# A change to a kernel

A Trainium2 kernel in Tile for eight cores. Each change is traced through the code before it is run; then its result is given, and at the end why.

## The inputs

From the reference program:

~~~python
kernel_name = 'mk_adaln_d1_jaxref_r4_ba4b26'
~~~

The reference program's inputs, by name, type and shape, before any split over the cores:

~~~text
L0_attn_inputs: bfloat16 [8, 1024, 256]
L0_attn_w_in: bfloat16 [768, 256]
L0_attn_w_out: bfloat16 [256, 256]
L0_attn_b_out: bfloat16 [256]
L0_ffn_W_r: bfloat16 [256, 256]
L0_ffn_W_k: bfloat16 [256, 256]
L0_ffn_W_v: bfloat16 [256, 256]
L0_ffn_mu_r: bfloat16 [256]
L0_ffn_mu_k: bfloat16 [256]
L0_c: bfloat16 [8, 256]
L0_wmod: bfloat16 [256, 1536]
~~~

## The kernel

This version passes the check below.

~~~python
import concourse.bass as bass
import concourse.tile as tile
from concourse import mybir
from concourse.libnrt import ArmIdentity, get_dma_mask_from_physical, logical_to_physical_core_id
BF = mybir.dt.bfloat16
F32 = mybir.dt.float32
ALU = mybir.AluOpType
ACT = mybir.ActivationFunctionType
AX = ("core_a", "core_b", "hbm")
NB = 8
H, HD = 16, 16
EPS = 1e-5
def input_shard_spec():
    return {"L0_attn_inputs": (AX, None, None), "L0_c": (AX, None)}
def _target(arm):
    base = arm.logical - arm.logical % 8
    phys = logical_to_physical_core_id(base)
    return phys, ArmIdentity(phys, n=128).pa
def kernel(tc, ins, outs):
    nc = tc.nc
    x_d, w_in_d, w_out_d, b_out_d = (ins[k] for k in ("L0_attn_inputs", "L0_attn_w_in", "L0_attn_w_out", "L0_attn_b_out"))
    wr_d, wk_d, wv_d = ins["L0_ffn_W_r"], ins["L0_ffn_W_k"], ins["L0_ffn_W_v"]
    mur_d, muk_d, c_d, wmod_d = ins["L0_ffn_mu_r"], ins["L0_ffn_mu_k"], ins["L0_c"], ins["L0_wmod"]
    out_d = outs[0]
    RING = 2
    DVE_RATE, PE_RATE = 0.9, 0.32
    ACCS = 1
    LAG = 4
    import contextlib
    with contextlib.ExitStack() as st:
        cst = st.enter_context(tc.sbuf_pool(name="cst", bufs=1))
        wk = st.enter_context(tc.sbuf_pool(name="wk", bufs=8))
        pp = st.enter_context(tc.sbuf_pool(name="pp", bufs=LAG + 4))
        ps_s = st.enter_context(tc.psum_pool(name="ps_s", bufs=RING))
        ps_a = st.enter_context(tc.psum_pool(name="ps_a", bufs=ACCS))
        ps_m = st.enter_context(tc.psum_pool(name="ps_m", bufs=8 - ACCS - 2 * RING))
        st.enter_context(tc.manual_schedule())
        xs = cst.tile([128, NB, 256], BF, name="xs")
        xv = x_d[0, :, :].rearrange("(b p) d -> p b d", p=128)
        win = cst.tile([128, 6, 256], BF, name="win")
        wiv = w_in_d[:, :].rearrange("(k p) d -> p k d", p=128)
        wmod = cst.tile([128, 2, 1536], BF, name="wmod")
        wmv = wmod_d[:, :].rearrange("(k p) e -> p k e", p=128)
        ccol = cst.tile([128, 2], BF, name="ccol")
        bcol = cst.tile([128, 2], BF, name="bcol")
        mur = cst.tile([128, 2], BF, name="mur")
        muk = cst.tile([128, 2], BF, name="muk")
        wout = cst.tile([128, 2, 256], BF, name="wout")
        wr = cst.tile([128, 2, 256], BF, name="wr")
        wkk = cst.tile([128, 2, 256], BF, name="wkk")
        wv = cst.tile([128, 2, 256], BF, name="wv")
        nc.sync.dma_start(out=xs[:, 0:2, :], in_=xv[:, 0:2, :])
        nc.scalar.dma_start(out=ccol[:], in_=c_d[0, :].rearrange("(k p) -> p k", p=128))
        nc.sync.dma_start(out=win[:, 0:4, :], in_=wiv[:, 0:4, :])
        nc.sync.dma_start(out=wmod[:, :, 0:512], in_=wmv[:, :, 0:512])
        nc.sync.dma_start(out=win[:, 4:6, :], in_=wiv[:, 4:6, :])
        nc.sync.dma_start(out=xs[:, 2:4, :], in_=xv[:, 2:4, :])
        nc.sync.dma_start(out=wmod[:, :, 512:1536], in_=wmv[:, :, 512:1536])
        for t, d in ((bcol, b_out_d), (mur, mur_d), (muk, muk_d)):
            nc.sync.dma_start(out=t[:], in_=d[:].rearrange("(k p) -> p k", p=128))
        for t, d in ((wout, w_out_d), (wr, wr_d), (wkk, wk_d), (wv, wv_d)):
            nc.sync.dma_start(out=t[:], in_=d[:, :].rearrange("(k p) d -> p k d", p=128))
        nc.sync.dma_start(out=xs[:, 4:8, :], in_=xv[:, 4:8, :])
        onesb = cst.tile([128, 512], BF, name="onesb")
        nc.vector.memset(onesb[:], 1.0)
        ident = cst.tile([128, 128], BF, name="ident")
        nc.gpsimd.affine_select(out=ident[:], in_=onesb[:, 0:128], compare_op=ALU.is_equal, fill=0.0, base=0,
                                pattern=[[-1, 128]], channel_multiplier=1)
        neghalf = cst.tile([128, 4], F32, name="neghalf")
        nc.gpsimd.memset(neghalf[:], -0.5)
        hm8 = cst.tile([128, 8], F32, name="hm8")
        nc.gpsimd.memset(hm8[:], 0.25)
        nc.gpsimd.affine_select(out=hm8[:], in_=hm8[:], compare_op=ALU.is_ge, fill=0.0, base=0,
                                pattern=[[-16, 8]], channel_multiplier=1)
        nc.gpsimd.affine_select(out=hm8[:], in_=hm8[:], compare_op=ALU.is_ge, fill=0.0, base=15,
                                pattern=[[16, 8]], channel_multiplier=-1)
        hm = cst.tile([128, 4], F32, name="hm")
        nc.vector.tensor_tensor(out=hm[:], in0=hm8[:, 0:4], in1=hm8[:, 4:8], op=ALU.add)
        KT = cst.tile([128, 2, 1024], BF, name="KT")
        QM = cst.tile([128, 2, 2, 4, 128], BF, name="QM")
        QM8 = cst.tile([128, NB - 2, 2, 8, 128], BF, name="QM8")
        V = cst.tile([128, NB, H, HD + 1], BF, name="V")
        h2T = cst.tile([128, 2, 1026], BF, name="h2T")
        xb = cst.tile([128, NB, 256], BF, name="xb")
        y = cst.tile([128, NB, 256], BF, name="y")
        rec = cst.tile([128, NB, H], F32, name="rec")
        recv = cst.tile([128, 8, NB, 256], BF, name="recv")
        def warm(out, n):
            nc.tensor.matmul(out, lhsT=onesb[:, 0:128], rhs=onesb[:, 0:n], start=True, stop=True, skip_group_check=True)
        wu = ps_s.tile([128, 512], F32, name="wu", tag="S")
        for _ in range(6):
            warm(wu[:], 512)
        sil = cst.tile([128, 2, 2], BF, name="sil")
        def mod_col(out, m):
            for k in range(2):
                for s in range(2):
                    nc.tensor.matmul(out, lhsT=wmod[:, k, m * 128:(m + 1) * 128], rhs=sil[:, k, s:s + 1],
                                     start=(k + s == 0), stop=(k + s == 2))
        modT = cst.tile([128, 12], F32, name="modT")
        winT = cst.tile([128, 2, 768], BF, name="winT")
        def ln_stats(src, name):
            st6 = wk.tile([128, 6], F32, name=name + "st", tag=name + "st")
            nc.vector.bn_stats(out=st6[:], in_=src)
            mv = wk.tile([128, 2], F32, name=name + "mv", tag=name + "mv")
            nc.vector.bn_aggr(out=mv[:], in_=st6[:])
            ve = wk.tile([128, 1], F32, name=name + "ve", tag=name + "ve")
            nc.vector.tensor_scalar(out=ve[:], in0=mv[:, 1:2], scalar1=EPS, scalar2=None, op0=ALU.add)
            rs = wk.tile([128, 1], F32, name=name + "rs", tag=name + "rs")
            nc.gpsimd.tensor_tensor(out=rs[:], in0=ve[:], in1=neghalf[:, 0:1], op=ALU.pow)
            return mv[:, 0:1], rs[:]
        mv1 = cst.tile([128, NB, 2], F32, name="mv1")
        ve1 = cst.tile([128, NB], F32, name="ve1")
        rs1 = cst.tile([128, NB], F32, name="rs1")
        def ln1_moments(i):
            st6 = wk.tile([128, 6], F32, name="l1st", tag="l1st")
            nc.vector.bn_stats(out=st6[:], in_=xs[:, i, :])
            nc.vector.bn_aggr(out=mv1[:, i, :], in_=st6[:])
        def ln1_rstd(lo, hi):
            nc.vector.tensor_scalar(out=ve1[:, lo:hi], in0=mv1[:, lo:hi, 1], scalar1=EPS, scalar2=None, op0=ALU.add)
            nc.gpsimd.tensor_tensor(out=rs1[:, lo:hi], in0=ve1[:, lo:hi], in1=neghalf[:, 0:hi - lo], op=ALU.pow)
        def ln_apply(src, mv, rs, name):
            xn = wk.tile([128, 256], BF, name=name + "xn", tag=name + "xn")
            nc.vector.tensor_scalar(out=xn[:], in0=src, scalar1=mv, scalar2=rs, op0=ALU.subtract, op1=ALU.mult)
            return xn
        def to_T(xn, dst, sc, bi, name, act=False):
            pts = [ps_m.tile([128, 2, 128], BF, name=name, tag="m") for _ in range(2 if act else 1)] * (1 if act else 2)
            for k in range(2):
                nc.tensor.transpose(pts[k][:, k, :], xn[:, k * 128:(k + 1) * 128], ident[:])
            for k in range(2):
                if act and k == 0:
                    nc.scalar.activation(out=dst(k), in_=pts[k][:, k, :], func=ACT.Identity, scale=sc[:, k:k + 1], bias=bi[:, k:k + 1])
                else:
                    nc.vector.tensor_scalar(out=dst(k), in0=pts[k][:, k, :], scalar1=sc[:, k:k + 1], scalar2=bi[:, k:k + 1],
                                            op0=ALU.mult, op1=ALU.add)
        def prep(b, early=False):
            xn = []
            for i in (b, b + 1):
                xn.append(ln_apply(xs[:, i, :], mv1[:, i, 0:1], rs1[:, i:i + 1], "l1"))
                if not early and i == b:
                    yield 1, 0.26, 0
            yield 2, 0.64, 0.26
            hT = wk.tile([128, 2, 2, 128], BF, name="hT", tag="hT")
            pts = [ps_m.tile([128, 2, 2, 128], BF, name="phT", tag="m") for _ in range(2 if early else 1)] * (1 if early else 2)
            for k in range(2):
                for i in range(2):
                    nc.tensor.transpose(pts[k][:, k, i, :], xn[i][:, k * 128:(k + 1) * 128], ident[:])
            for k in range(2):
                sc, bi = modT[:, 2 + k:3 + k], modT[:, k:k + 1]
                if early and k == 0:
                    nc.scalar.activation(out=hT[:, k], in_=pts[k][:, k], func=ACT.Identity, scale=sc, bias=bi)
                else:
                    nc.vector.tensor_scalar(out=hT[:, k], in0=pts[k][:, k], scalar1=sc, scalar2=bi, op0=ALU.mult, op1=ALU.add)
            if early:
                yield
            else:
                yield 2, 0, 0.26
            tok = slice(b * 128, (b + 2) * 128)
            qk = []
            for s in range(2):
                pk = ps_m.tile([128, 2, 256], F32, name="pqk", tag="m")
                qk.append(pk)
                for g in range(2):
                    if not early and s + g:
                        yield 1, 0.6 * g, 0.26
                    for k in range(2):
                        nc.tensor.matmul(pk[:, g, :], lhsT=winT[:, k, s * 256 + g * 128:s * 256 + (g + 1) * 128],
                                         rhs=hT[:, k].rearrange("p b q -> p (b q)"), start=(k == 0), stop=(k == 1))
                if s == 0:
                    qT = wk.tile([128, 2, 256], BF, name="qT", tag="qT")
                    nc.vector.tensor_copy(out=qT[:], in_=pk[:])
                elif early:
                    nc.scalar.activation(out=KT[:, :, tok], in_=pk[:], func=ACT.Copy)
                else:
                    nc.vector.tensor_copy(out=KT[:, :, tok], in_=pk[:])
            q4 = qT[:].rearrange("p g (b q) -> p b g q", b=2)
            if early:
                nc.scalar.activation(out=QM[:, b:b + 2, :, 3, :], in_=q4, func=ACT.Copy, scale=hm[:, 3:4])
                for e in range(3):
                    nc.vector.tensor_scalar(out=QM[:, b:b + 2, :, e, :], in0=q4, scalar1=hm[:, e:e + 1], scalar2=None, op0=ALU.mult)
            else:
                for e in range(8):
                    if e % 2 == 0:
                        yield 1, 0.52, 0
                    nc.vector.tensor_scalar(out=QM8[:, b - 2:b, :, e, :], in0=q4, scalar1=hm8[:, e:e + 1], scalar2=None, op0=ALU.mult)
            yield 1, 0, 0.26
            pv = ps_m.tile([128, 2, 256], F32, name="pv", tag="m")
            for i in range(2):
                for k in range(2):
                    nc.tensor.matmul(pv[:, i, :], lhsT=hT[:, k, i, :], rhs=winT[:, k, 512:768], start=(k == 0), stop=(k == 1))
                if i == 0 and not early:
                    yield 1, 0.6, 0.26
            nc.vector.tensor_copy(out=V[:, b:b + 2, :, 0:HD], in_=pv[:].rearrange("p b (h d) -> p b h d", h=H))
        def ln1_late():
            for i in range(4, NB):
                ln1_moments(i)
                yield 1, 0.45, 0
            ln1_rstd(4, NB)
            yield 3, 0, 0
        W = {}
        gates = cst.tile([128, 4], F32, name="gates")
        mus = cst.tile([128, 8], F32, name="mus")
        bbc = cst.tile([128, 256], BF, name="bbc")
        def weights2():
            pm = ps_m.tile([128, 8], F32, name="pmod", tag="m")
            for m in range(4, 12):
                mod_col(pm[:, m - 4:m - 3], m)
                if m in (5, 7, 9):
                    yield 1, 0.07 * (m == 9), 0.2
            nc.vector.tensor_copy(out=modT[:, 4:12], in_=pm[:])
            yield 2, 0.85, 0
            nc.vector.tensor_scalar(out=modT[:, 8:10], in0=modT[:, 8:10], scalar1=1.0, scalar2=None, op0=ALU.add)
            sgs, abs_ = [], []
            for o, m, f in ((0, 4, 1.0), (2, 10, 0.5)):
                sg = cst.tile([128, 2], F32, name=f"sg{o}")
                nc.vector.tensor_scalar(out=sg[:], in0=modT[:, m:m + 2], scalar1=0.0, scalar2=2.0 * f, op0=ALU.is_ge, op1=ALU.mult)
                ab = cst.tile([128, 2], F32, name=f"ab{o}")
                nc.vector.tensor_scalar(out=ab[:], in0=modT[:, m:m + 2], scalar1=-1.0, scalar2=0.25, op0=ALU.mult, op1=ALU.max)
                sgs.append(sg), abs_.append(ab)
            for o, m, f in ((0, 4, 1.0), (2, 10, 0.5)):
                nc.vector.tensor_tensor(out=abs_[o // 2][:], in0=modT[:, m:m + 2], in1=abs_[o // 2][:], op=ALU.max)
            for o, m in ((0, mur), (4, muk)):
                nc.vector.tensor_copy(out=mus[:, o:o + 2], in_=m[:])
                nc.vector.tensor_scalar(out=mus[:, o + 2:o + 4], in0=m[:], scalar1=-1.0, scalar2=1.0, op0=ALU.mult, op1=ALU.add)
            for o, m, f in ((0, 4, 1.0), (2, 10, 0.5)):
                nc.vector.scalar_tensor_tensor(out=gates[:, o:o + 2], in0=sgs[o // 2][:], scalar=-f, in1=abs_[o // 2][:], op0=ALU.add, op1=ALU.mult)
            yield 1, 0.45, 0
            bg = cst.tile([128, 2], F32, name="bg")
            nc.vector.tensor_tensor(out=bg[:], in0=bcol[:], in1=gates[:, 0:2], op=ALU.mult)
            bls = []
            for k in range(2):
                bl = cst.tile([128, 128], BF, name=f"bl{k}")
                nc.vector.tensor_scalar(out=bl[:], in0=onesb[:, 0:128], scalar1=bg[:, k:k + 1], scalar2=None, op0=ALU.mult)
                bls.append(bl)
            yield 2, 0.33, 0.13
            pb = ps_m.tile([128, 256], F32, name="pb", tag="m")
            for k in range(2):
                nc.tensor.matmul(pb[:, k * 128:(k + 1) * 128], lhsT=bls[k][:], rhs=ident[:], start=True, stop=True)
            nc.vector.tensor_copy(out=bbc[:], in_=pb[:])
            yield 1, 0.4, 0
            def tr(src, name):
                pt = ps_m.tile([128, 2, 256], BF, name=name, tag="m")
                for k in range(2):
                    for e in range(2):
                        nc.tensor.transpose(pt[:, k, e * 128:(e + 1) * 128], src[:, e, k * 128:(k + 1) * 128], ident[:])
                return pt
            for src, o, name in ((wout, 0, "woT"), (wv, 2, "wvT")):
                g = cst.tile([128, 2, 256], BF, name=name + "g")
                for e in range(2):
                    nc.vector.tensor_scalar(out=g[:, e, :], in0=src[:, e, :], scalar1=gates[:, o + e:o + e + 1], scalar2=None, op0=ALU.mult)
                yield 1, 0.33, 0.26
                pt = tr(g, name + "p")
                t = cst.tile([128, 2, 256], BF, name=name)
                nc.vector.tensor_copy(out=t[:], in_=pt[:])
                W[name] = t
                yield 1, 0.4, 0
            for src, o, name in ((wkk, 4, "wkT"), (wr, 0, "wrT")):
                pt = tr(src, name + "p")
                W[name] = [cst.tile([128, 2, 256], BF, name=f"{name}{s}") for s in range(2)]
                for s in range(2):
                    for k in range(2):
                        nc.vector.tensor_scalar(out=W[name][s][:, k, :], in0=pt[:, k, :], scalar1=mus[:, o + 2 * s + k:o + 2 * s + k + 1], scalar2=None, op0=ALU.mult)
                yield 1, 1.03, 0.26
        A = {}
        def normalise(i, acc):
            nc.vector.reciprocal(out=rec[:, i, :], in_=acc[:, :, HD])
            A[i] = cst.tile([128, H, HD], BF, name=f"A{i}")
            nc.vector.tensor_tensor(out=A[i][:], in0=acc[:, :, 0:HD], in1=rec[:, i, :].unsqueeze(2).to_broadcast([128, H, HD]), op=ALU.mult)
        def post(i, tail=False):
            gap = 2 if i < 6 else 1
            pt = ps_m.tile([128, 2, 128], BF, name="paT", tag="m")
            Af = A[i][:].rearrange("p h d -> p (h d)")
            for k in range(2):
                nc.tensor.transpose(pt[:, k, :], Af[:, k * 128:(k + 1) * 128], ident[:])
            aT = wk.tile([128, 2, 128], BF, name="aT", tag="aT")
            nc.vector.tensor_copy(out=aT[:], in_=pt[:])
            for b in ([0, 1] if i == 0 else [i + 1] if i + 1 < NB else []):
                nc.gpsimd.tensor_tensor(out=xb[:, b, :], in0=xs[:, b, :], in1=bbc[:], op=ALU.add)
            yield gap, 0.34, 0.26
            po = ps_m.tile([128, 256], F32, name="po", tag="m")
            for k in range(2):
                nc.tensor.matmul(po[:], lhsT=aT[:, k, :], rhs=W["woT"][:, k, :], start=(k == 0), stop=(k == 1))
            x1 = wk.tile([128, 256], BF, name="x1", tag="x1")
            nc.vector.tensor_tensor(out=x1[:], in0=po[:], in1=xb[:, i, :], op=ALU.add)
            if not tail:
                yield 1, 0.5, 0
            stats = ln_stats(x1[:], "l2")
            yield 2, 0.26, 0
            xn = ln_apply(x1[:], *stats, "l2")
            yield gap, 0.5, 0.13
            o = 2 + i * 128
            to_T(xn, lambda k: h2T[:, k, o:o + 128], modT[:, 8:10], modT[:, 6:8], "ph2T", act=tail)
            pk = ps_m.tile([128, 2, 128], F32, name="pfk", tag="m")
            kr = wk.tile([128, 2, 128], BF, name="kr", tag="kr")
            k2 = wk.tile([128, 2, 128], BF, name="k2", tag="k2")
            for d in range(2):
                yield 1 if d else gap, 0.34 * d, 0.26
                n = 0
                for s in range(2):
                    for k in range(2):
                        nc.tensor.matmul(pk[:, d, :], lhsT=W["wkT"][s][:, k, d * 128:(d + 1) * 128], rhs=h2T[:, k, o - s:o - s + 128], start=(n == 0), stop=(n == 3))
                        n += 1
            nc.vector.tensor_scalar(out=kr[:], in0=pk[:], scalar1=0.0, scalar2=None, op0=ALU.max)
            nc.vector.tensor_tensor(out=k2[:], in0=kr[:], in1=kr[:], op=ALU.mult)
            pr = ps_m.tile([128, 256], F32, name="pfr", tag="m")
            n = 0
            for s in range(2):
                yield 1, 0, 0.26
                for k in range(2):
                    nc.tensor.matmul(pr[:], lhsT=h2T[:, k, o - s:o - s + 128], rhs=W["wrT"][s][:, k, :], start=(n == 0), stop=(n == 3))
                    n += 1
            t = wk.tile([128, 256], BF, name="t", tag="t")
            nc.scalar.activation(out=t[:], in_=pr[:], func=ACT.Tanh, scale=0.5)
            yield gap, 0.34, 0.26
            pv = ps_m.tile([128, 256], F32, name="pfv", tag="m")
            for d in range(2):
                nc.tensor.matmul(pv[:], lhsT=k2[:, d, :], rhs=W["wvT"][:, d, :], start=(d == 0), stop=(d == 1))
            u = wk.tile([128, 256], BF, name="u", tag="u")
            nc.vector.scalar_tensor_tensor(out=u[:], in0=t[:], scalar=1.0, in1=pv[:], op0=ALU.add, op1=ALU.mult)
            nc.vector.tensor_tensor(out=y[:, i, :], in0=x1[:], in1=u[:], op=ALU.add)
        ov = out_d[:, :, :].rearrange("r (b p) d -> p r b d", p=128)
        with tc.collective(replica_groups=[list(range(8))], shared_outs=[recv[:]], sems=NB) as cc:
            def send(i):
                for arm in tc.SwitchCoreId([mybir.EngineType.Pool, mybir.EngineType.SP], n=128):
                    phys, pa = _target(arm)
                    r = arm.logical % 8
                    if r:
                        cc.remote_dma(recv[:, r, i, :], y[:, i, :], remote_sem=cc.sems[i], pid=pa.pnc, routing_id=pa.rid,
                                      dma_engine_mask=get_dma_mask_from_physical(int(arm), phys))
                    else:
                        if i == 0:
                            cc.wait_entry_barrier(synchronizes=[recv[:]])
                        tot = 0
                        for q in range(int(arm) // 8 * 8, int(arm) // 8 * 8 + 8):
                            if q != int(arm):
                                tot += bin(get_dma_mask_from_physical(q, int(arm))).count("1")
                        cc.wait_inc(cc.sems[i], tot, acquire=[recv[:, 1:8, i, :]])
                        nc.sync.dma_start(out=ov[:, 0, i, :], in_=y[:, i, :])
                        nc.sync.dma_start(out=ov[:, 1:8, i, :], in_=recv[:, 1:8, i, :])
            units = [(i, j, g) for i in range(NB) for j in [i] + list(range(i)) for g in range(2)]
            N = len(units)
            first_of = {i: min(n for n, x in enumerate(units) if x[0] == i) for i in range(NB)}
            last_of = {i: max(n for n, x in enumerate(units) if x[0] == i) for i in range(NB)}
            acc = {}
            pend = {}
            def scores(n, whole=False):
                i, j, g = units[n]
                S = ps_s.tile([128, 2, 4, 128], F32, name="S", tag="S")
                for t in range(2):
                    b = 64 * t
                    if i < 2:
                        nc.tensor.matmul(S[:, t], lhsT=KT[b:b + 64, g, j * 128:(j + 1) * 128], rhs=QM[b:b + 64, i, g],
                                         start=True, stop=True, tile_position=(b, 0))
                    elif whole:
                        nc.tensor.matmul(S[:, t], lhsT=KT[:, g, j * 128:(j + 1) * 128], rhs=QM8[:, i - 2, g, 4 * t:4 * t + 4],
                                         start=True, stop=True)
                    else:
                        nc.tensor.matmul(S[:, t], lhsT=KT[b:b + 64, g, j * 128:(j + 1) * 128], rhs=QM8[b:b + 64, i - 2, g, 4 * t:4 * t + 4],
                                         start=True, stop=True, tile_position=(b, 0))
                P = pp.tile([128, 8, 128], BF, name="P", tag="P")
                nc.scalar.activation(out=P[:], in_=S[:].rearrange("p t e q -> p (t e) q"), func=ACT.Exp)
                if j == i:
                    nc.gpsimd.affine_select(out=P[:], in_=P[:], compare_op=ALU.is_ge, fill=0.0, base=0,
                                            pattern=[[0, 8], [1, 128]], channel_multiplier=-1)
                pend[n] = P
            def values(n):
                i, j, g = units[n]
                P = pend.pop(n)
                if n == first_of[i]:
                    acc[i] = ps_a.tile([128, H, HD + 1], F32, name="acc", tag="acc")
                for e in range(8):
                    h = g * 8 + e
                    nc.tensor.matmul(acc[i][:, h, :], lhsT=P[:, e, :], rhs=V[:, j, h, :],
                                     start=(n == first_of[i] and e == 0), stop=(n == last_of[i] and e == 7), skip_group_check=True)
                if n == last_of[i]:
                    normalise(i, acc.pop(i))
            ln1_moments(0)
            ln1_moments(1)
            ln1_rstd(0, 2)
            th = cst.tile([128, 2], F32, name="th")
            nc.scalar.activation(out=th[:], in_=ccol[:], func=ACT.Tanh, scale=0.5)
            ch = cst.tile([128, 2], F32, name="ch")
            nc.vector.tensor_scalar(out=ch[:], in0=ccol[:], scalar1=0.5, scalar2=None, op0=ALU.mult)
            silf = cst.tile([128, 2], F32, name="silf")
            nc.vector.scalar_tensor_tensor(out=silf[:], in0=th[:], scalar=1.0, in1=ch[:], op0=ALU.add, op1=ALU.mult)
            nc.vector.tensor_copy(out=sil[:, :, 0], in_=silf[:])
            nc.vector.tensor_tensor(out=sil[:, :, 1], in0=silf[:], in1=sil[:, :, 0], op=ALU.subtract)
            nc.gpsimd.memset(V[:, :, :, HD:HD + 1], 1.0)
            nc.gpsimd.memset(h2T[:, :, 0:2], 0.0)
            pT = ps_s.tile([128, 4, 256], BF, name="pwT", tag="S")
            for e in range(4):
                for k in range(2):
                    nc.tensor.transpose(pT[:, e, k * 128:(k + 1) * 128], win[:, e, k * 128:(k + 1) * 128], ident[:])
            nc.scalar.activation(out=winT[:, :, 0:256].rearrange("p k (e f) -> p e k f", e=2),
                                 in_=pT[:, 0:2, :].rearrange("p e (k f) -> p e k f", k=2), func=ACT.Copy)
            wu = ps_s.tile([128, 512], F32, name="wu", tag="S")
            p01 = prep(0, True)
            next(p01)
            nc.vector.tensor_copy(out=winT[:, :, 256:512].rearrange("p k (e f) -> p e k f", e=2),
                                  in_=pT[:, 2:4, :].rearrange("p e (k f) -> p e k f", k=2))
            pm = ps_m.tile([128, 4], F32, name="pmod", tag="m")
            for m in range(4):
                mod_col(pm[:, m:m + 1], m)
            nc.vector.tensor_copy(out=modT[:, 0:2], in_=pm[:, 0:2])
            nc.vector.tensor_scalar(out=modT[:, 2:4], in0=pm[:, 2:4], scalar1=1.0, scalar2=None, op0=ALU.add)
            next(p01)
            ln1_moments(2)
            ln1_moments(3)
            ln1_rstd(2, 4)
            next(p01)
            pT2 = ps_m.tile([128, 2, 256], BF, name="pwT2", tag="m")
            for e in range(2):
                for k in range(2):
                    nc.tensor.transpose(pT2[:, e, k * 128:(k + 1) * 128], win[:, 4 + e, k * 128:(k + 1) * 128], ident[:])
            scores(0)
            scores(1)
            nc.vector.tensor_copy(out=winT[:, :, 512:768].rearrange("p k (e f) -> p e k f", e=2),
                                  in_=pT2[:].rearrange("p e (k f) -> p e k f", k=2))
            p23 = prep(2)
            next(p23)
            next(p23)
            for _ in p01:
                pass
            class Side:
                def __init__(self, name, gen, at, dve=0.3, pe=0.0):
                    self.name, self.gen, self.at, self.dve, self.pe = name, gen, at, dve, pe
            side = []
            done = {"p0"}
            sends = []
            credit = [1.2, 0.6]
            pe_used = [0]
            todo, hold = [], [0]
            def advance(x, now):
                credit[0] -= x.dve
                credit[1] -= x.pe
                pe_used[0] += x.pe
                try:
                    w, x.dve, x.pe = next(x.gen)
                    x.at = now + w
                except StopIteration:
                    side.remove(x)
                    done.add(x.name)
                    if x.name[0] == "o":
                        sends.append((now + 3, int(x.name[1:])))
            def step(now):
                for x in list(side):
                    if x.at <= now and (x.name[0] != "o" or "w" in done) and (x.name[0] != "p" or x.name == "p2" or "l" in done) and (x.name == "p4" or credit[0] > 0 and (x.pe == 0 or credit[1] > 0)):
                        advance(x, now)
            def flush_sends(now):
                for x in list(sends):
                    if x[0] <= now:
                        send(x[1])
                        sends.remove(x)
            for name, gen, at in (("l", ln1_late(), 3), ("p4", prep(4), 8), ("w", weights2(), 8), ("p6", prep(6), 24)):
                side.append(Side(name, gen, at))
            n = 2
            while n < N + LAG:
                fast = n < 14 or n > 46
                credit[0] = min(credit[0] + (1.3 if fast else DVE_RATE), 1.3)
                credit[1] = min(credit[1] + (0.6 if fast else PE_RATE), 0.6)
                for _ in range({2: 1, 3: 2, 4: 3, 5: 3, 6: 2, 7: 2}.get(n, 0)):
                    next(p23, None)
                if n < N:
                    i = units[n][0]
                    while i > 3 and f"p{i // 2 * 2}" not in done:
                        advance([x for x in side if x.name == f"p{i // 2 * 2}"][0], n)
                if n >= LAG:
                    todo.append(n - LAG)
                if n == N + LAG - 1:
                    hold[0] = 0
                if hold[0] > 0:
                    hold[0] -= 1
                else:
                    for _ in range(2 if n < N else 9):
                        if not todo or hold[0] > 0:
                            break
                        m = todo.pop(0)
                        values(m)
                        if m == last_of[units[m][0]]:
                            credit[0] -= 0.5
                            side.append(Side(f"o{units[m][0]}", post(units[m][0], units[m][0] == NB - 1), n + 1, 0.2, 0.13))
                            hold[0] = 1
                pe_used[0] = 0
                step(n)
                if n < N:
                    scores(n, pe_used[0] < 0.2)
                flush_sends(n)
                n += 1
            while side or sends:
                credit[:] = 9.0, 9.0
                step(n)
                flush_sends(n)
                n += 1
~~~

## The check

Each version is built for the chip and then run in the instruction-level simulator with its race detector on. The run must end, and the outputs must be finite and agree with the reference within bounds. A version can fail by a data race, a semaphore race, a deadlock, NaN or inf, wrong values, a read of memory that it has not written, or a refusal by the build. The simulator fills memory that was never written with NaN and refuses most reads of bytes that still belong to an earlier tile. Tile gives a tile its slot at its first write; tiles of one tag take their slots in the order in which the code first writes them, while other ready work may be reordered; a deadlock over slots is found when the kernel is built. The race detector takes semaphore waits and drains, with what follows from them, as order. Queue order serves between TensorE's matmuls and transposes, except in the row-tile case below; on another engine it does not order a compute instruction's write after an earlier compute instruction's read, whatever the distance. It also counts as data races, when nothing orders them, two engines on one PSUM bank and 32-partition quadrant, reads included; two matmuls from different row tiles of one tiling mode into one bank and quadrant; and two Pool instructions in which different Q7 cores both read or both write the same 16 partitions, the cores being counted from each operand's start partition. A wait on an engine's compute instruction covers its earlier compute instructions. Most reads of SBUF or PSUM bytes last written under another tensor's name are refused, padding included.

## Change 1, to the kernel above

~~~diff
--- before.py
+++ after.py
@@ -85,6 +85,9 @@
         y = cst.tile([128, NB, 256], BF, name="y")
         rec = cst.tile([128, NB, H], F32, name="rec")
         recv = cst.tile([128, 8, NB, 256], BF, name="recv")
+        flag = cst.tile([1, 16], F32, name="flag")
+        flags = cst.tile([1, 8, 16], F32, name="flags")
+        flagi = cst.tile([1, 1], mybir.dt.int32, name="flagi")
         def warm(out, n):
             nc.tensor.matmul(out, lhsT=onesb[:, 0:128], rhs=onesb[:, 0:n], start=True, stop=True, skip_group_check=True)
         wu = ps_s.tile([128, 512], F32, name="wu", tag="S")
@@ -263,7 +266,7 @@
         A = {}
         def normalise(i, acc):
             nc.vector.reciprocal(out=rec[:, i, :], in_=acc[:, :, HD])
-            A[i] = cst.tile([128, H, HD], BF, name=f"A{i}")
+            A[i] = wk.tile([128, H, HD], BF, name="A", tag="A")
             nc.vector.tensor_tensor(out=A[i][:], in0=acc[:, :, 0:HD], in1=rec[:, i, :].unsqueeze(2).to_broadcast([128, H, HD]), op=ALU.mult)
         def post(i, tail=False):
             gap = 2 if i < 6 else 1
@@ -318,8 +321,8 @@
             nc.vector.scalar_tensor_tensor(out=u[:], in0=t[:], scalar=1.0, in1=pv[:], op0=ALU.add, op1=ALU.mult)
             nc.vector.tensor_tensor(out=y[:, i, :], in0=x1[:], in1=u[:], op=ALU.add)
         ov = out_d[:, :, :].rearrange("r (b p) d -> p r b d", p=128)
-        with tc.collective(replica_groups=[list(range(8))], shared_outs=[recv[:]], sems=NB) as cc:
-            def send(i):
+        with tc.collective(replica_groups=[list(range(8))], shared_outs=[recv[:], flags[:]], sems=NB + 1) as cc:
+            def send(i, cc=cc):
                 for arm in tc.SwitchCoreId([mybir.EngineType.Pool, mybir.EngineType.SP], n=128):
                     phys, pa = _target(arm)
                     r = arm.logical % 8
@@ -336,6 +339,24 @@
                         cc.wait_inc(cc.sems[i], tot, acquire=[recv[:, 1:8, i, :]])
                         nc.sync.dma_start(out=ov[:, 0, i, :], in_=y[:, i, :])
                         nc.sync.dma_start(out=ov[:, 1:8, i, :], in_=recv[:, 1:8, i, :])
+            ext = cst.tile([128, 4], F32, name="ext")
+            def extremes(part):
+                r = rec[:, 0:NB - 1, :] if part == 0 else rec[:, NB - 1, :]
+                r = r.rearrange("p b h -> p (b h)") if part == 0 else r
+                nc.vector.tensor_reduce(out=ext[:, part:part + 1], in_=r, op=ALU.max, axis=mybir.AxisListType.X)
+                nc.vector.tensor_reduce(out=ext[:, 2 + part:3 + part], in_=r, op=ALU.min, axis=mybir.AxisListType.X)
+            def tell():
+                extremes(1)
+                low = wk.tile([128, 2], F32, name="low", tag="low")
+                nc.vector.tensor_scalar(out=low[:], in0=ext[:, 2:4], scalar1=1e-25, scalar2=None, op0=ALU.is_lt)
+                bad = wk.tile([128, 2], BF, name="bad", tag="bad")
+                nc.vector.scalar_tensor_tensor(out=bad[:], in0=ext[:, 0:2], scalar=1e25, in1=low[:], op0=ALU.is_gt, op1=ALU.add)
+                yield 1, 0.1, 0.1
+                pf = ps_m.tile([1, 16], F32, name="pflag", tag="m")
+                for k in range(2):
+                    nc.tensor.matmul(pf[:], lhsT=bad[:, k:k + 1], rhs=onesb[:, 0:16], start=(k == 0), stop=(k == 1))
+                nc.vector.tensor_copy(out=flag[:], in_=pf[:])
+                cc.remote_dma_broadcast_einops(flags[:], flag[:], remote_sem=cc.sems[NB], repeat="R p f -> S p R f")
             units = [(i, j, g) for i in range(NB) for j in [i] + list(range(i)) for g in range(2)]
             N = len(units)
             first_of = {i: min(n for n, x in enumerate(units) if x[0] == i) for i in range(NB)}
@@ -465,6 +486,8 @@
                         advance([x for x in side if x.name == f"p{i // 2 * 2}"][0], n)
                 if n >= LAG:
                     todo.append(n - LAG)
+                if n == N - 6:
+                    extremes(0)
                 if n == N + LAG - 1:
                     hold[0] = 0
                 if hold[0] > 0:
@@ -477,6 +500,8 @@
                         values(m)
                         if m == last_of[units[m][0]]:
                             credit[0] -= 0.5
+                            if units[m][0] == NB - 1:
+                                side.append(Side("t", tell(), n, 0.2, 0.13))
                             side.append(Side(f"o{units[m][0]}", post(units[m][0], units[m][0] == NB - 1), n + 1, 0.2, 0.13))
                             hold[0] = 1
                 pe_used[0] = 0
@@ -490,3 +515,66 @@
                 step(n)
                 flush_sends(n)
                 n += 1
+            cc.wait_inc(cc.sems[NB], 16, acquire=[flags[:]])
+        worst = wk.tile([1, 1], F32, name="worst", tag="worst")
+        nc.vector.tensor_reduce(out=worst[:], in_=flags[:].rearrange("p r f -> p (r f)"), op=ALU.max, axis=mybir.AxisListType.X)
+        nc.vector.tensor_copy(out=flagi[:], in_=worst[:])
+        unsafe = nc.values_load(flagi[:], min_val=0, max_val=4096)
+        with tc.If(unsafe != 0):
+            later = cst.tile([128, 128], BF, name="later")
+            nc.gpsimd.memset(later[:], 0.0)
+            nc.gpsimd.affine_select(out=later[:], in_=later[:], compare_op=ALU.is_ge, fill=-1e38, base=0,
+                                    pattern=[[-1, 128]], channel_multiplier=1)
+            own = cst.tile([128, H], BF, name="own")
+            nc.vector.tensor_tensor(out=own[:], in0=ident[:, 0:H], in1=ident[:, H:2 * H], op=ALU.add)
+            nm = cst.tile([128, 128], BF, name="nm")
+            nc.vector.memset(nm[:], 0.0)
+            Q01 = cst.tile([128, 2, 2, 8, 128], BF, name="Q01")
+            nc.vector.memset(Q01[:], 0.0)
+            for b in range(2):
+                for t in range(2):
+                    nc.vector.tensor_copy(out=Q01[64 * t:64 * t + 64, b, :, 4 * t:4 * t + 4, :], in_=QM[64 * t:64 * t + 64, b])
+            with tc.collective(replica_groups=[list(range(8))], shared_outs=[recv[:]], sems=NB) as cc2:
+                for i in range(NB):
+                    q8 = Q01[:, i] if i < 2 else QM8[:, i - 2]
+                    negm = wk.tile([128, H], F32, name="negm", tag="negm")
+                    n_keys = (i + 1) * 128
+                    for h in range(H):
+                        S = ps_s.tile([128, 1024], F32, name="Sq", tag="S")
+                        for lo in range(0, n_keys, 512):
+                            hi = min(lo + 512, n_keys)
+                            nc.tensor.matmul(S[:, lo:hi], lhsT=q8[:, h // 8, h % 8, :], rhs=KT[:, h // 8, lo:hi], start=True, stop=hi < n_keys, skip_group_check=True)
+                        nc.tensor.matmul(S[:, i * 128:n_keys], lhsT=ident[:], rhs=later[:], start=False, stop=True, skip_group_check=True)
+                        nc.vector.tensor_reduce(out=negm[:, h:h + 1], in_=S[:, 0:n_keys], op=ALU.max, axis=mybir.AxisListType.X, negate=True)
+                    nc.vector.tensor_copy(out=nm[:, 0:H], in_=negm[:])
+                    nc.vector.tensor_tensor(out=nm[:, H:2 * H], in0=negm[:], in1=nm[:, 0:H], op=ALU.subtract)
+                    pt = ps_m.tile([128, 128], BF, name="pnm", tag="m")
+                    nc.tensor.transpose(pt[:], nm[:], ident[:])
+                    nmT = wk.tile([128, 128], BF, name="nmT", tag="nmT", bufs=1)
+                    nc.vector.tensor_copy(out=nmT[:], in_=pt[:])
+                    nmx = wk.tile([128, H, 128], BF, name="nmx", tag="nmx", bufs=1)
+                    nc.vector.tensor_tensor(out=nmx[:], in0=nmT[:].unsqueeze(1).to_broadcast([128, H, 128]),
+                                            in1=own[:].unsqueeze(2).to_broadcast([128, H, 128]), op=ALU.mult)
+                    a = ps_a.tile([128, H, HD + 1], F32, name="acc", tag="acc")
+                    mine = [n for n, x in enumerate(units) if x[0] == i]
+                    for n in mine:
+                        _, j, g = units[n]
+                        S = ps_s.tile([128, 2, 4, 128], F32, name="S", tag="S")
+                        for t in range(2):
+                            nc.tensor.matmul(S[:, t], lhsT=KT[:, g, j * 128:(j + 1) * 128], rhs=q8[:, g, 4 * t:4 * t + 4], start=True, stop=False)
+                            nc.tensor.matmul(S[:, t], lhsT=onesb[:, 0:128], rhs=nmx[:, g * 8 + 4 * t:g * 8 + 4 * t + 4], start=False, stop=True)
+                        P = pp.tile([128, 8, 128], BF, name="P", tag="P")
+                        if j == i:
+                            nc.vector.tensor_scalar(out=S[:], in0=S[:], scalar1=80.0, scalar2=None, op0=ALU.min)
+                        nc.scalar.activation(out=P[:], in_=S[:].rearrange("p t e q -> p (t e) q"), func=ACT.Exp)
+                        if j == i:
+                            nc.gpsimd.affine_select(out=P[:], in_=P[:], compare_op=ALU.is_ge, fill=0.0, base=0,
+                                                    pattern=[[0, 8], [1, 128]], channel_multiplier=-1)
+                        for e in range(8):
+                            h = g * 8 + e
+                            nc.tensor.matmul(a[:, h, :], lhsT=P[:, e, :], rhs=V[:, j, h, :], start=(n == mine[0] and e == 0),
+                                             stop=(n == mine[-1] and e == 7), skip_group_check=True)
+                    normalise(i, a)
+                    for _ in post(i):
+                        pass
+                    send(i, cc2)
~~~

### Trace

1. Hunks in order.
 - New `cst` tiles: `flag` [1,16], `flags` [1,8,16], `flagi` [1,1] int32.
 - `A{i}` moves from `cst` to pool `wk`, tag "A", 8 slots.
 - The collective gains `flags` as a shared output and a ninth semaphore; `send` takes `cc`.
 - `extremes` and `tell` reduce `rec` into `ext`, multiply into a PSUM tile of tag "m" and broadcast `flag`.
 - The loop calls `extremes(0)` at `n == N - 6` and appends a Side "t".
 - After the loop: a wait of 16 on `cc.sems[NB]`, a reduction, `values_load`, and a `tc.If` holding a second attention with a running-maximum shift and a second collective.

2. Space in `cst`, bytes per partition, small tiles rounded to 32. The old tiles without A: xs 4096, win 3072, wmod 6144, four columns 128, four weights 4096, onesb 1024, ident 256, neghalf/hm8/hm 96, KT 4096, QM 4096, QM8 24576, V 4352, h2T 4128, xb 4096, y 4096, rec 512, recv 32768, sil and modT 96, winT 3072, statistics 128, gates/mus/bbc 576, sg/ab/bg/bl 672, woT and wvT with their g 4096, wkT and wrT 4096, th/ch/silf 96. That is 114464. New: 64 + 512 + 32 + 32 + 256 + 32 + 256 + 8192 (`Q01`) = 9376. Sum 123840.

3. Pool `wk`: nine tags of 512 (A included), hT and qT of 1024, small tags 320: 6976 × 8 = 55808; `nmT` and `nmx` with `bufs=1` add 256 + 4096. Pool `pp` is 8 × 2048 = 16384. The total is 200384 against about 208 KiB, so about 12 KiB remain.

4. PSUM: `Sq` is [128,1024] F32, 4096 bytes, the same two banks as `S`. `pflag`, `pnm` fit one bank each in tag "m". Four banks + 1 + 3 = 8, unchanged.

5. Is `rec[:, 0:7]` fully written when `extremes(0)` is issued? N = 2·36 = 72, so the call is at n = 66. `last_of[6]` is 2·28 − 1 = 55; it enters `todo` at n = 59. Holds cost one pass each and two values are issued per pass, so the queue is caught up and `normalise(6)` comes out near 59 or 60. The reduction at 66 follows in program order. First trip `normalise(0)` at about n = 5 is far earlier.

6. And `rec[:, 7]`? Unit 71 enters at n = 75, where `hold[0] = 0`; `values(71)` calls `normalise(7)` before `side.append(Side("t", ...))`. `tell` runs later, from `step`. All four `ext` columns are then written: part 0 writes 0 and 2, part 1 writes 1 and 3. Both `low` and `bad` therefore read initialised bytes. Same-engine read-after-write on VectorE needs a wait, which Tile emits from its tracked dependencies.

7. Does Side "t" run to its end? In `step` its name starts with neither "o" nor "p", so only `at` and credit gate it, and the final loop sets credit to 9.0. On StopIteration it adds no send. It runs: segment one, then matmul, copy and broadcast.

8. Can "t" jam tag "m"? Its `pf` is first written and evacuated within one segment. `post(7)` holds at most `pk` over a yield, and `to_T(act=True)` takes two slots within a segment. Every earlier slot is released by an instruction already issued, and no release waits on a later write of the tag. No cycle appears.

9. Operands of the flag matmul: `bad[:, k:k+1]` is bf16 K=128, M=1, rhs 16 columns, output [1,16] F32. The two matmuls form one group with start at k=0. The value is at most 256, inside `max_val=4096`. `tensor_copy` from F32 to int32 gives a whole number.

10. The broadcast: pattern `R p f -> S p R f` puts each core's `flag` into column R of `flags` on each core S, 8 × 16 = the whole [1,8,16]. Does 16 match the increments? In `send` the count comes from engine masks of seven senders; here eight senders would each have to add two. Sixteen DMA engines over eight destinations gives two each, which fits. The helper's body is not printed and the Trainium skill does not say; the count is consistent but not closed by a printed line.

11. Is there a wait cycle across cores? Core 0 waits in `send(0..6)` on its Pool/SP queues before its broadcast; other cores issue those sends without needing core 0's flag. `send(7)` is queued after Side "o7" ends plus three steps, so on each core the broadcast can come before it. The wait for 16 stands after the loop, when every core has issued its broadcast. The chain ends.

12. Entry ordering for `flags`: core 0 calls `wait_entry_barrier(synchronizes=[recv[:]])`, which does not name `flags`. `flags` is listed in `shared_outs`, and apart from the broadcast no local DMA or compute instruction touches it before `cc.wait_inc(..., acquire=[flags[:]])`. So no other local access exists for a remote write to race with. How the helper itself takes the barrier is not printed.

13. The branch: would it be taken? It needs a reciprocal denominator above 1e25 or below 1e-25. The sum of `exp` includes the diagonal key; layer-normalised inputs that passed in bf16 keep it well inside. Hence `unsafe` is 0 on all cores, and because the maximum is taken over all eight flags, the cores agree even otherwise. The body is built but presumably skipped.

14. Body legality. `Q01[64*t:...]` copies partitions onto the same partitions, shapes [64,2,4,128] both sides. `Sq` matmuls are at most 512 columns; for i = 7 the mask goes to columns 896:1024, inside bank two; for i = 0 columns 0:128. `nmx` slices [128,4,128] match `S[:, t]`. VectorE in-place `min` on `S` is F32 in PSUM with one PSUM input. The transpose writes bf16 from bf16. GpSimd touches only `later`, `P` and `xb`, all SBUF.

15. Body names: `W`, `mus`, `modT` and `h2T` were written in the main path; `post(i)` reads `A[i]` just set by `normalise(i, a)`. Tag "A" has eight slots, so the main path uses each once, and the branch reuses them after their last readers. `send(i, cc2)` uses sems 0..7 of a collective with eight.

16. Whether the builder allows a collective within `tc.If`, with `cst` tiles first written there, is not decided by printed lines; the language offers such blocks as discrete units, and nothing printed forbids it.

17. Weighing: no certain fault was found. The riskiest new access is the read of `flags` in the `worst` reduction, ordered by `cc.wait_inc(cc.sems[NB], 16, acquire=[flags[:]])`. The residual risks are a wrong count of 16 there (a hang or race) and a build refusal over the collective in the branch. The forecast is a pass.

Verdict before the run: it passes the check (chance of passing: 69 in 100).

### Result

The version passed the check.

## Why change 1 passed

A near version read memory that it had not written, or went out of bounds:

~~~text
concourse.bass_interp.WorkerFailure: Worker process crashed during simulation: 3 (exit code 1), 4 (exit code 1), 6 (exit code 1), 7 (exit code 1), 8 (exit code 1)
Worker 3 raised RuntimeError: Attempt to read data for sbuf tensor ext_183 (id: 43) accessed memory that's partially uninitialized
(The other workers' errors are in this exception's `raised`, and on stderr.)
~~~

From that version to this one:

~~~diff
--- before.py
+++ after.py
@@ -487,4 +487,6 @@
                 if n >= LAG:
                     todo.append(n - LAG)
+                if n == N - 6:
+                    extremes(0)
                 if n == N + LAG - 1:
                     hold[0] = 0
@@ -509,5 +511,4 @@
                 flush_sends(n)
                 n += 1
-            extremes(0)
             while side or sends:
                 credit[:] = 9.0, 9.0
~~~

The place most likely to break was the first read of `ext` in `tell()`. Side "t" is appended with `at` equal to `n`, and `step(n)` follows in the same pass, so when credit allows, `tell()`'s first segment is issued inside the main loop. There `extremes(1)` writes columns 1 and 3, then `low` reads `ext[:, 2:4]` and `bad` reads `ext[:, 0:2]`. Columns 0 and 2 come only from `extremes(0)`.

The near version called `extremes(0)` after the main loop, so `tell()` could read two unwritten columns. Its message, `ext_183` "partially uninitialized", fits that half-written tile. It names no instruction, but the likely reader is `low`, the first.

This version issues `extremes(0)` at `n == N - 6`, which is 66, nine passes before `values(71)` creates "t" at 75. It is not too early either: unit 55, the last of block 6, enters `todo` at 59, the backlog after block 5 is gone by 47, and `normalise(6)` is issued at 59, so `rec[:, 0:NB - 1, :]` is written.

The rule is the check's: no VectorE instruction, such as `low` here, may read bytes not yet written. On the flags, `wait_inc` only declares the count; the `worst` reduction, reading acquired `flags`, waits for 16, eight pushes of 2.

On a chip. No chip run of this version is shown, and a pass in the simulator leaves that open.

The trace in hindsight. The forecast was right. Steps 5 and 6 decided it, though step 6 did not note that "t" can run in the pass that appends it.

Step 1, "running-maximum shift": `negm` is the full maximum over `n_keys`, taken before any exp.
Step 8, "holds at most `pk` over a yield": `pr` also spans the yield at `s = 1`, one tile at a time.
Step 9, "at most 256": `bad` can be 2, so 128 × 2 × 2 = 512, still under 4096.
Step 11, "Core 0 waits in send(0..6) on its Pool/SP queues": `wait_inc` itself executes nothing here; accesses to acquired buffers wait.
Step 14, "GpSimd touches only `later`, `P` and `xb`": through `post(i)`, `ln_stats` also runs the `pow` there, from `ve` and `neghalf` into `rs`; these are in SBUF too.

Step 10 guessed the 2 per sender; steps 10, 12 and 16 rested on unprinted helpers. The pass settles the build and count doubts. Step 13's "presumably skipped" stays unshown.

To carry over. When a generator queued as side work reads a tile filled in two calls, check that both calls are issued before its first read, even if the scheduler advances it in the earliest pass in which it can, and after the data they reduce is written.
